# A change to a kernel

A Trainium2 kernel in raw Bass. Each change is traced through the code before it is run; then its result is given, and at the end why.

## The inputs

The reference program's inputs, by name, type and shape:

~~~text
x: float32 [4, 512, 512]
ctx_1024: float32 [4, 512, 256]
L0_xattn_in_proj_w: float32 [512, 256]
L0_xattn_conv_w: float32 [512, 4]
L0_xattn_conv_b: float32 [512]
L0_xattn_x_proj_w: float32 [48, 512]
L0_xattn_dt_proj_w: float32 [512, 16]
L0_xattn_dt_proj_b: float32 [512]
L0_xattn_A_log: float32 [512, 16]
L0_xattn_D: float32 [512]
L0_ffn_wa: float32 [512, 16]
L0_ffn_rg: float32 [16, 512, 256]
L0_ffn_rgb: float32 [16, 256]
L0_ffn_rw1: float32 [16, 512, 256]
L0_ffn_rb1: float32 [16, 256]
L0_ffn_rw2: float32 [16, 256, 512]
L0_ffn_rb2: float32 [16, 512]
L0_ffn_sg: float32 [2, 512, 256]
L0_ffn_sgb: float32 [2, 256]
L0_ffn_sw1: float32 [2, 512, 256]
L0_ffn_sb1: float32 [2, 256]
L0_ffn_sw2: float32 [2, 256, 512]
L0_ffn_sb2: float32 [2, 512]
~~~

## The kernel

This version passes the check below. Parts that the changes do not touch are left out, as marked.

~~~python
from contextlib import ExitStack
import concourse.bass as bass
from concourse import mybir
F32 = mybir.dt.float32
F32R = mybir.dt.float32r
I32 = mybir.dt.int32
U32 = mybir.dt.uint32
ALU = mybir.AluOpType
ACT = mybir.ActivationFunctionType
AX_X = mybir.AxisListType.X
P = 128
BANK = 512
B, L, D = 4, 512, 512
DM, DI, DS, DR, DC = 256, 512, 16, 16, 4
E, SH, F, TOPK = 16, 2, 256, 2
T = B * L
NT = T // P
LT = L // P
EC = DI // P
KC = D // P
MC = DM // P
FC = F // P
STEPS = B * DS
NBLK = (T * TOPK + E * (P - 1)) // P
SLOTS = 4
RING = 4
CROWS = 8
AHEAD = 3
GROUP = NT // 2
XD = DR + 2 * DS
EPS = 1e-5
def kernel_body(nc, x, ctx_t, in_proj_t, conv_w, conv_b, x_proj_t, dt_proj_t, dt_b,
                               a_log, d_skip, wa, r_up, r_b1, r_down, r_b2, s_up, s_bg, s_b1,
                               s_down, s_b2, out):
    xn_dram = nc.dram_tensor("xn_scratch", [T + P, D], F32, kind="Internal").ap()
    cm_dram = nc.dram_tensor("cm_rows", [B, DS, L], F32, kind="Internal").ap()
    with ExitStack() as ctx:
        def sb(name, shape, dt=F32):
            return ctx.enter_context(nc.sbuf_tensor(name, shape, dt))
        def sem(name):
            return ctx.enter_context(nc.semaphore(name))
        ps = ctx.enter_context(nc.psum_tensor("ps", [P, 8, BANK], F32))
        r0 = sb("r0", [P, 10240])
        with ExitStack() as first:
            mem = first.enter_context(nc.sbuf_tensor("mem", [P, 3 * EC * T], F32))
            acc = first.enter_context(nc.sbuf_tensor("acc", [P, NT, DI], F32))
        split = sb("split", [P, 3 * EC * T])
        acc_again = sb("acc_again", [P, NT * DI])
        ru, rd, rt = (mem[:, i * EC * T:(i + 1) * EC * T] for i in range(3))
        split_u, split_d, split_t = (split[:, i * EC * T:(i + 1) * EC * T] for i in range(3))
        def view(region, start, *shape):
            n = 1
            for s in shape:
                n *= s
            v = region[:, start:start + n]
            if len(shape) == 2:
                v = v.rearrange("p (a b) -> p a b", b=shape[1])
            if len(shape) == 3:
                v = v.rearrange("p (a b c) -> p a b c", b=shape[1], c=shape[2])
            return v
# ... lines 61 to 71 left out
        PROJ_BANK = (0, 1, 4, 5)
        DT_BANK = (6, 7)
        TURN_BANK = ((0, 1, 4, 5), (0, 1, 4, 5), (0, 1, 4, 5), (6, 7, 4, 5))
# ... lines 75 to 78 left out
        def on_pool(k):
            return range(EC) if k % 2 else range(EC - 1)
        def pool_units(k):
            return (EC - 1) * k + k // 2
        def vector_units(k):
            return (k + 1) // 2
        A_TILES = range(LT - 1)
        Y_BANK = 4
# ... lines 87 to 89 left out
        SIDE_BANK = (4, 5, 6, 7)
        x_head, x_rest = (tuple(view(split_u, (2 * i + part) * KC * L, KC, L) for i in range(2)) for part in range(2))
        UPS, DOWNS = SH * KC * 2 * F, SH * FC * D
        HALF = UPS // SH // 2
# ... lines 94 to 101 left out
        GATE_BANK = ((0, 1, 2, 3), SIDE_BANK, SIDE_BANK, SIDE_BANK)
        SPLIT_AT = {2 * DS + 8: 0, 2 * DS + 11: 1, 2 * DS + 14: 2, 3 * DS + 1: 3, 3 * DS + 8: 4, 3 * DS + 11: 5}
        def one_pass(ap):
            return ap.bitcast(F32R)
        UP = KC * 2 * F
        up_w = view(r0, 0, SLOTS, UP)
        xg = view(r0, 10240 - RING * D, RING, D)
        B1_AT = EC * T - E // 2 * D
        B2_AT = B1_AT + E * 2 * F
        LATE_AT = B2_AT + E * D
        down_w = view(mem, 0, SLOTS, FC * D).rearrange("p s (c d) -> p s c d", c=FC)
        b2_all = view(mem, B2_AT, E, D)
        xgt = view(split, LATE_AT, 2, D)
        hyt = view(mem, LATE_AT + 4 * D, 2, F)
        b1_all = view(mem, B1_AT, E, 2 * F)
        hb = view(mem, LATE_AT + 2 * D, 2, 2 * F)
        hg = view(mem, LATE_AT + 4 * D + 4 * F, 2, F)
        hy = view(mem, LATE_AT + 4 * D + 6 * F, 2, F)
        ident = sb("ident", [P, P])
        before = sb("before", [P, P])
        ones = sb("ones", [P, P])
        xproj_sb = sb("xproj_sb", [P, EC, XD])
# ... lines 124 to 165 left out
        with ExitStack() as listing:
            blk_val = listing.enter_context(nc.sbuf_tensor("blk_val", [P, 2, GROUP, 2 * NBLK], F32))
        blk_val_again = sb("blk_val_again", [P, 2 * GROUP * 2 * NBLK])
# ... lines 169 to 180 left out
        y_sb = (sg[:, 0], sg[:, 1], sb2_sb[:, 0], sb2_sb[:, 1])
# ... lines 182 to 185 left out
        blk_hot = blk_cmp[:].rearrange("p j e -> p (j e)")[:, 0:GROUP * NBLK].rearrange("p (g j) -> p g j", j=NBLK)
        blk_f = sb("blk_f", [P, NBLK])
        blk_e = sb("blk_e", [P, NBLK], I32)
        blk_new = sb("blk_new", [P, NBLK])
        blk_run = sb("blk_run", [P, NBLK])
        blk_load = sb("blk_load", [P, NBLK], I32)
        blk_slot = sb("blk_slot", [P, NBLK], I32)
        ids = sb("ids", [P, NBLK], U32)
        row_w = sb("row_w", [P, NBLK])
        up_head = view(acc_again, 0, 2, 2 * UP)[:, :, 0:UP]
        up_rest = view(acc_again, 0, 2, 2 * UP)[:, :, UP:2 * UP]
        xgt_rest = view(blk_val_again, 0, 2, D)
        names = """
        waits_passed loaded_first loaded_scan loaded_b1 loaded_b2 loaded_shared loaded_sup loaded_sdown
        ctx_0 ctx_1 ctx_2 ctx_3
        consts_zeroed consts_made dskip_made nega_made
        proj_ready conv_first conv_tap conv_done u_ready
        xd_ready xd_copied bc_ready bc_copied dt_ready relu_made abs_made exp_made onep_made lost_made
        ln_made relu_less delta_ready du_made dut_ready dut_copied_a dut_copied_v
        decay_zeroed decay_ready dbut_made_p dbut_made_a dbu_ready state_ready weighed_p weighed_v y_turned y_drained
        cm_stored cb_0 cb_1 cb_2 cb_3 cb_4 cb_5 cb_6 cb_7
# ... lines 207 to 218 left out
        S = {n: sem(n) for n in names}
        def tile(tensor, t):
            return tensor[:, bass.ds(t, 1)].rearrange("p o n -> p (o n)")
        def since(eng, semaphore, count):
            if not (isinstance(count, int) and count <= 0):
                eng.wait_ge(semaphore, count)
        def wait_apart(eng, semaphore, count):
            eng.wait_ge(semaphore, count)
            eng.sem_inc(S["waits_passed"], 1)
        def up_weights(slot_j):
            return up_w[:, bass.ds(slot_j, 1)].rearrange("p o n -> p (o n)")
        def down_weights(slot_j, fc):
            return down_w[:, bass.ds(slot_j, 1), fc].rearrange("p o d -> p (o d)")
        block = ctx.enter_context(nc.Block())
        ds = bass.ds
        @block.sync
        def _(sp):
            s = S
            sp.dma_start(inp_sb, in_proj_t).then_inc(s["loaded_first"], 16)
            sp.dma_start(convw_sb[:], conv_w).then_inc(s["loaded_first"], 16)
# ... lines 239 to 283 left out
            sp.wait_ge(s["xn_even_stored"], 16 * NT // 2)
            sp.wait_ge(s["xn_odd_stored"], 16 * NT // 2)
            def load(weights, r_weights, loaded, j, r):
                e = sp.value_load(blk_e[0:1, ds(j, 1)], min_val=0, max_val=E - 1)
                new = sp.value_load(blk_load[0:1, ds(j, 1)], min_val=0, max_val=1)
                slot_j = sp.value_load(blk_slot[0:1, ds(j, 1)], min_val=0, max_val=SLOTS - 1)
                sp.dma_start(weights[:, ds(slot_j, 1)], r_weights[ds(e, 1)].rearrange("e p n -> p e n"), cond=new).then_inc(s[f"{loaded}_{r}"], 16)
            def load_up(j, r):
                if not isinstance(j, int) or j >= SLOTS:
                    wait_apart(sp, s["upr_made"], j - SLOTS + 1)
                load(up_w, r_up, "up", j, r)
            def load_down(j, r):
                if not isinstance(j, int) or j >= SLOTS:
                    wait_apart(sp, s["o_ready"], j - SLOTS + 1)
                load(down_w, r_down, "down", j, r)
            for j in range(SLOTS):
                load_up(j, j)
            sp.wait_ge(s["sh_ready"], SH * FC * (B - 1))
            for j in range(SLOTS):
# ... lines 303 to 321 left out
        def _(pool):
# ... lines 323 to 342 left out
            pool.wait_ge(s["consts_made"], 8)
            pool.tensor_scalar(early_f[:], tok_f[:], float(T), 1.0, ALU.subtract, ALU.mult).then_inc(s["consts_made"], 1)
            pool.tensor_scalar(pad_f[:], tok_f[:, 0:1], float(T), 1.0, ALU.add, ALU.mult).then_inc(s["consts_made"], 1)
            pool.wait_ge(s["loaded_scan"], 16 * 5)
            for b in range(B):
                pool.wait_ge(s["u_ready"], EC * (b + 1))
                for ec in range(EC):
                    pool.tensor_scalar(d_u[:, b, ec], u[:, b, ec], dskip_sb[:, ec:ec + 1], 1.0,
                                       ALU.mult, ALU.mult).then_inc(s["dskip_made"], 1)
            def rstd_first(b):
                pool.wait_ge(s["ln1_var"], b + 1)
                since(pool, s["gate_ready"], EC * b)
                pool.tensor_tensor(rstd[:], var_eps[:], minus_half[:], ALU.pow).then_inc(s["ln1_rstd"], 1)
            rstd_first(0)
            pool.wait_ge(s["bc_copied"], B)
            def turned_product(k):
                t = (k // DS) * LT + LT - 1
                pool.wait_ge(s["dut_copied_v"], 2 * (k // DS + 1))
                if k < 2:
                    pool.wait_ge(s["dut_ready"], LT * (k + 1))
                since(pool, s["dbu_ready"], EC * (k - 1))
                pool.tensor_scalar(dbu_t[:, k % 2, LT - 1], du_t[:, t], bc[:, t, DR + k % DS:DR + k % DS + 1],
                                   1.0, ALU.mult, ALU.mult).then_inc(s["dbut_made_p"], 1)
            def weigh(k):
                pool.wait_ge(s[f"cb_{k % CROWS}"], 16 * (k // CROWS + 1))
                for ec in on_pool(k):
                    pool.wait_ge(s["state_ready"], EC * k + 2 * (ec // 2) + 2)
                    pool.tensor_tensor(state[:, k % 2, ec], state[:, k % 2, ec], cb[:, k % CROWS], ALU.mult).then_inc(
                        s["weighed_p"], 1)
            def rest(to, value, head, made):
                pool.tensor_tensor(one_pass(to), value, head, ALU.subtract).then_inc(s[made], 1)
            def weight_rests(c):
                pool.wait_ge(s["wh_made"], c + 1)
                if c < 4:
                    cols = slice(c * HALF, (c + 1) * HALF)
                    rest(sup_rest_all[:, cols], sup_raw[:, cols], sup_head_all[:, cols], "wr_made")
                else:
                    cols = slice((c - 4) * HALF, (c - 3) * HALF)
                    rest(sdown_rest_all[:, cols], sdown_raw[:, cols], sdown_head_all[:, cols], "wr_made")
# ... lines 382 to 395 left out
            def rstd_second(b):
                pool.wait_ge(s["ln2_var"], b + 1)
                pool.tensor_tensor(rstd2[:], var_eps2[:], minus_half[:], ALU.pow).then_inc(s["ln2_rstd"], 1)
            def base(b):
                for lt in range(LT):
                    t = b * LT + lt
                    pool.wait_ge(s["xn_ready"], t + 1)
                    pool.tensor_tensor(acc[:, t], acc[:, t], xn[b % 2][:, lt], ALU.add).then_inc(s["base_xn"], 1)
                    pool.wait_ge(s["base_xn"], t + 1)
                    pool.tensor_tensor(acc[:, t], acc[:, t], sb2_sb[:, 0], ALU.add).then_inc(s["base_ready"], 1)
# ... lines 406 to 416 left out
            def store_base(t):
                pool.wait_ge(s["so_added"], t + 1)
                pool.dma_start(out[t * P:(t + 1) * P, :], acc[:, t]).then_inc(s["early_stored" if t < NT // 2 else "late_stored"], 16)
            for t in range(NT - LT):
                store_base(t)
# ... lines 422 to 425 left out
            def fetch(j):
                pool.indirect_dma_start(out=xg[:, j % RING], out_offset=None, in_=xn_dram,
                                        in_offset=bass.IndirectOffsetOnAxis(ids[:, j:j + 1], 0)).then_inc(
                                            s[f"xg_{j % RING}"], 16)
            for j in range(RING):
# ... lines 431 to 434 left out
            pool.wait_ge(s["early_stored"], 16 * NT // 2)
            pool.wait_ge(s["late_stored"], 16 * NT // 2)
            BEHIND = 4
            for i in range(NBLK + BEHIND):
                if i + RING < NBLK:
                    pool.wait_ge(s["xgt_ready"], i + 1)
                    fetch(i + RING)
                j = i - BEHIND
                if j < 0:
                    continue
                pool.wait_ge(s["yb_ready"], j + 1)
                pool.tensor_scalar(y_sb[j % RING], y_sb[j % RING], row_w[:, j:j + 1], 1.0, ALU.mult, ALU.mult).then_inc(
                    s["y_ready"], 1)
                if j >= 2:
                    pool.wait_ge(s["y_odd" if j % 2 else "y_even"], 16 * (j // 2))
                if 0 < j < 3:
                    pool.wait_ge(s["y_even" if j % 2 else "y_odd"], 16)
                elif j >= 3:
                    landed = pool.value_load(blk_wait[0:1, j:j + 1], min_val=16, max_val=16 * NBLK)
                    wait_apart(pool, s["y_even" if j % 2 else "y_odd"], landed)
                wait_apart(pool, s["y_ready"], j + 1)
                pool.indirect_dma_start(out=out, out_offset=bass.IndirectOffsetOnAxis(ids[:, j:j + 1], 0),
                                        in_=y_sb[j % RING], in_offset=None, compute_op=ALU.add).then_inc(
                                            s["y_odd" if j % 2 else "y_even"], 16)
            pool.wait_ge(s["y_even"], 16 * ((NBLK + 1) // 2))
            pool.wait_ge(s["y_odd"], 16 * (NBLK // 2))
        @block.scalar
        def _(act):
            s = S
            act.preload_act_table(ACT.Silu)
            act.wait_ge(s["loaded_first"], 16 * 3)
            def last_tap(i):
                act.wait_ge(s["proj_ready"], i + 1)
                since(act, s["u_ready"], i - 3)
                act.activation(conv[:, i % 4], ps[:, PROJ_BANK[i % 4]], ACT.Identity, bias=convb_sb[:, i % EC:i % EC + 1],
                               scale=convw_sb[:, i % EC, DC - 1:DC]).then_inc(s["conv_first"], 1)
            def silu(i):
                b, ec = i // EC, i % EC
                act.wait_ge(s["conv_done"], i + 1)
                act.activation(u[:, b, ec], conv[:, i % 4], ACT.Silu).then_inc(s["u_ready"], 1)
            def copy_x_dbl(b):
                act.wait_ge(s["xd_ready"], b + 1)
                act.copy(x_dbl[0:XD, b], ps[0:XD, 2]).then_inc(s["xd_copied"], 1)
            def copy_bc(b):
                act.wait_ge(s["bc_ready"], b + 1)
                act.copy(bc[:, b * LT:(b + 1) * LT].rearrange("p t c -> p (t c)"),
                         ps[:, 3, 0:LT * XD]).then_inc(s["bc_copied"], 1)
            def copies(b, part):
                if part == 1:
                    copy_x_dbl(b)
                if part == 2:
                    copy_bc(b)
            def magnitudes(b, ecs):
                for ec in ecs:
                    act.wait_ge(s["dt_ready"], b * EC + ec + 1)
                    act.activation(e_abs[:, b % 2, ec], ps[:, DT_BANK[ec % 2]], ACT.Abs,
                                   bias=dtb_sb[:, ec:ec + 1]).then_inc(s["abs_made"], 1)
                    act.activation(delta[:, b, ec], ps[:, DT_BANK[ec % 2]], ACT.Relu,
                                   bias=dtb_sb[:, ec:ec + 1]).then_inc(s["relu_made"], 1)
# ... lines 494 to 511 left out
            def exponential(b):
                act.wait_ge(s["abs_made"], EC * (b + 1))
                act.activation(e_abs[:, b % 2], e_abs[:, b % 2], ACT.Exp, scale=-1.0).then_inc(s["exp_made"], 1)
            def logarithm(b):
                act.wait_ge(s["lost_made"], b + 1)
                act.activation(one_e[:, b % 2], one_e[:, b % 2], ACT.Ln).then_inc(s["ln_made"], 1)
            def copy_du(b):
                for lt in range(0, LT, 2):
                    t = b * LT + lt
                    act.wait_ge(s["dut_ready"], t + 1)
                    act.copy(du_t[:, t], ps[:, TURN_BANK[b][lt]]).then_inc(s["dut_copied_a"], 1)
            exponential(0)
            copies(1, 2)
# ... lines 525 to 544 left out
            def decays(k):
                b, n = k // DS, k % DS
                act.wait_ge(s["delta_ready"], b + 1)
                if k < 2:
                    act.wait_ge(s["relu_less"], k + 3)
                for ec in range(EC):
                    since(act, s["state_ready"], EC * (k - 2) + ec + 1)
                    act.activation(decay[:, k % 2, ec, 1:L], delta[:, b, ec, 1:L], ACT.Exp,
                                   scale=nega[:, ec, n:n + 1]).then_inc(s["decay_ready"], 1)
            def turned_products(k):
                act.wait_ge(s["dut_copied_v"], 2 * (k // DS + 1))
                act.wait_ge(s["dut_copied_a"], 2 * (k // DS + 1))
                if k < 2:
                    act.wait_ge(s["dut_ready"], LT * (k + 1))
                since(act, s["dbu_ready"], EC * (k - 1))
                for lt in A_TILES:
                    t = (k // DS) * LT + lt
                    act.activation(dbu_t[:, k % 2, lt], du_t[:, t], ACT.Copy,
                                   scale=bc[:, t, DR + k % DS:DR + k % DS + 1]).then_inc(s["dbut_made_a"], 1)
            def drain(b):
                act.wait_ge(s["y_turned"], EC * DS * (b + 1))
                for lt in range(LT):
                    act.copy(acc[:, b * LT + lt], ps[:, Y_BANK + lt]).then_inc(s["y_drained"], 1)
            def weight_heads(c):
                if c < 4:
                    act.wait_ge(s["loaded_sup"], 16)
                    cols = slice(c * HALF, (c + 1) * HALF)
                    act.copy(one_pass(sup_head_all[:, cols]), sup_raw[:, cols]).then_inc(s["wh_made"], 1)
                else:
                    act.wait_ge(s["loaded_sdown"], 16)
                    cols = slice((c - 4) * HALF, (c - 3) * HALF)
                    act.copy(one_pass(sdown_head_all[:, cols]), sdown_raw[:, cols]).then_inc(s["wh_made"], 1)
            turned_products(0)
            decays(0)
# ... lines 579 to 581 left out
            for k in range(1, STEPS):
# ... lines 583 to 587 left out
                if k == 2 * DS:
                    act.wait_ge(s["loaded_shared"], 16 * 4)
                    act.copy(one_pass(wa_head[:]), wa_raw[:]).then_inc(s["wah_made"], 1)
                if k in SPLIT_AT:
                    weight_heads(SPLIT_AT[k])
            def gates(b):
                act.wait_ge(s["ln1_ready"], b + 1)
                if b == 0:
                    act.wait_ge(s["decay_ready"], EC * STEPS)
                since(act, s["gt_ready"], LT * b)
                for ec in range(EC):
                    act.activation(gates_of[b][:, ec], xb[b % 2][:, ec], ACT.Silu, bias=shift[:, ec:ec + 1],
                                   scale=rstd[:, ec:ec + 1]).then_inc(s["gate_ready"], 1)
            def turn_normed(b):
                for lt in range(LT):
                    t = b * LT + lt
                    act.wait_ge(s["xnt_ready"], t + 1)
                    if b >= 2:
                        act.wait_ge(s["sh_ready"], SH * FC * (b - 1))
                        act.wait_ge(s["scores_ready"], b - 1)
                    act.copy(one_pass(x_head[b % 2][:, :, lt * P:(lt + 1) * P]), ps[:, SIDE_BANK[lt]].rearrange(
                        "p (k n) -> p k n", n=P)).then_inc(s["xnt_copied"], 1)
            def gelu(i):
                q = i % (SH * FC)
                act.wait_ge(s["sh_ready"], i + 1)
                since(act, s["sy_ready"], i - 1)
                act.activation(sg[:, i % 2], ps[:, 2 * (i % 2)], ACT.Gelu,
                               bias=sbg_sb[:, q // FC, q % FC:q % FC + 1]).then_inc(s["sg_ready"], 1)
            def hidden_heads(i):
                q = i % (SH * FC)
                act.wait_ge(s["sy_ready"], i + 1)
                act.copy(one_pass(sy_head[:, q]), sy_raw[:, q]).then_inc(s["syh_made"], 1)
            def copy_scores(b):
                act.wait_ge(s["scores_ready"], b + 1)
                since(act, s["logits_ready"], LT * (b - 1))
                act.copy(scores[b % 2], ps[0:E, SIDE_BANK[1]]).then_inc(s["scores_copied"], 1)
            def copy_logits(first, last):
                act.wait_ge(s["logits_ready"], LT * (last + 1))
                act.copy(aff[:, first * LT:(last + 1) * LT].rearrange("p t e -> p (t e)"),
                         ps[:, SIDE_BANK[0], first * LT * E:(last + 1) * LT * E]).then_inc(s["logits_copied"], 1)
            act.preload_act_table(ACT.Silu)
            gates(0)
# ... lines 630 to 665 left out
            hidden_heads(9)
            for i in range(10, 16):
                gelu(i)
                if i > 10:
                    hidden_heads(i - 1)
            hidden_heads(15)
            def turn_tokens(j, half):
                act.wait_ge(s["xgt_ready"], j + 1)
                since(act, s["h_ready"], j - 1)
                act.copy(one_pass(xgt[:, half]), ps[:, 4 + half]).then_inc(s["xgt_copied"], 1)
            def weight_head(j, r, round_):
                slot_j = act.value_load(blk_slot[0:1, ds(j, 1)], min_val=0, max_val=SLOTS - 1)
                act.wait_ge(s[f"up_{r}"], 16 * (round_ + 1))
                since(act, s["h_ready"], j - 1)
                act.copy(one_pass(up_head[:, r % 2]), up_weights(slot_j)).then_inc(s["uph_made"], 1)
            def hidden_gate(j, half):
                act.wait_ge(s["hb_ready"], j + 1)
                act.activation(hg[:, half], hb[:, half, 0:F], ACT.Gelu).then_inc(s["hg_ready"], 1)
            def turn_hidden(j, half):
                act.wait_ge(s["hyt_ready"], j + 1)
                since(act, s["o_ready"], j - 1)
                act.copy(hyt[:, half], ps[:, 2 + half, 0:F]).then_inc(s["hyt_copied"], 1)
            def step(j, round_, r):
                if not isinstance(j, int) or j + 2 < NBLK:
                    weight_head(j + 2, (r + 2) % RING, round_ + (r + 2) // RING)
                    turn_tokens(j + 2, r % 2)
                hidden_gate(j, r % 2)
                turn_hidden(j, r % 2)
            act.wait_ge(s["blocks_ready"], 3)
            act.wait_ge(s["early_stored"], 16 * NT // 2)
            weight_head(0, 0, 0)
            act.wait_ge(s["so_ready"], NT)
            turn_tokens(0, 0)
            turn_tokens(1, 1)
            act.wait_ge(s["late_stored"], 16 * NT // 2)
            weight_head(1, 1, 0)
            for j in range(RING):
                step(j, 0, j)
            with act.Fori(1, (NBLK - 2) // RING) as jj:
                for r in range(RING):
                    step(RING * jj + r, jj, r)
            for j in range((NBLK - 2) // RING * RING, NBLK):
                step(j, j // RING, j % RING)
        @block.vector
        def _(dve):
            s = S
            for i in range(NT):
                dve.wait_ge(s["conv_first"], i + 1)
                c, ec = conv[:, i % 4], i % EC
                for back in range(1, DC):
                    if back > 1:
                        dve.wait_ge(s["conv_tap"], (DC - 2) * i + back - 1)
                    dve.scalar_tensor_tensor(
                        out=c[:, back:L], in0=ps[:, PROJ_BANK[i % 4], 0:L - back],
                        scalar=convw_sb[:, ec, DC - 1 - back:DC - back], in1=c[:, back:L],
                        op0=ALU.mult, op1=ALU.add).then_inc(s["conv_done" if back == DC - 1 else "conv_tap"], 1)
            def one_and_lost(b):
                e_b, one_b = e_abs[:, b % 2], one_e[:, b % 2]
                dve.wait_ge(s["exp_made"], b + 1)
                since(dve, s["delta_ready"], b - 1)
                dve.tensor_scalar(one_b, e_b, 1.0, None, ALU.add).then_inc(s["onep_made"], 1)
                dve.wait_ge(s["onep_made"], b + 1)
                dve.scalar_tensor_tensor(out=e_b, in0=one_b, scalar=-1.0, in1=e_b, op0=ALU.add,
                                         op1=ALU.subtract).then_inc(s["lost_made"], 1)
            def less_lost(b):
                dve.wait_ge(s["lost_made"], b + 1)
                dve.wait_ge(s["relu_made"], EC * (b + 1))
                dve.tensor_tensor(delta[:, b], delta[:, b], e_abs[:, b % 2], ALU.subtract).then_inc(s["relu_less"], 1)
            def add_logarithm(b):
                d = delta[:, b]
                dve.wait_ge(s["ln_made"], b + 1)
                dve.wait_ge(s["relu_less"], b + 1)
                dve.tensor_tensor(d, one_e[:, b % 2], d, ALU.add).then_inc(s["delta_ready"], 1)
            def delta_u(b):
                dve.wait_ge(s["delta_ready"], b + 1)
                dve.wait_ge(s["xd_ready"], b + 1)
                dve.wait_ge(s["dskip_made"], EC * (b + 1))
                dve.tensor_tensor(u[:, b], delta[:, b], u[:, b], ALU.mult).then_inc(s["du_made"], 1)
            def first_norm(b):
                dve.wait_ge(s["x_odd" if b % 2 else "x_even"], 16 * (b // 2 + 1))
# ... lines 746 to 754 left out
                dve.scalar_tensor_tensor(out=shift[:], in0=meanvar[:, :, 0], scalar=-1.0, in1=rstd[:],
                                         op0=ALU.mult, op1=ALU.mult).then_inc(s["ln1_ready"], 1)
            def copy_du(b):
                for lt in range(1, LT, 2):
                    t = b * LT + lt
                    dve.wait_ge(s["dut_ready"], t + 1)
                    dve.tensor_copy(du_t[:, t], ps[:, TURN_BANK[b][lt]]).then_inc(s["dut_copied_v"], 1)
# ... lines 762 to 781 left out
            for half in range(2):
                dve.memset(decay[:, half, :, 0:1], 0.0).then_inc(s["decay_zeroed"], 1)
            dve.wait_ge(s["decay_zeroed"], 2)
            dve.wait_ge(s["cm_stored"], 16 * B)
            def scans(k):
                half = k % 2
                for ec in range(0, EC, 2):
                    since(dve, s["y_turned"], EC * (k - 2) + ec + 2)
                    dve.wait_ge(s["decay_ready"], EC * k + ec + 2)
                    dve.wait_ge(s["dbu_ready"], EC * k + ec + 2)
                    dve.tensor_tensor_scan(state[:, half, ec:ec + 2].rearrange("p e l -> p (e l)"),
                                           decay[:, half, ec:ec + 2].rearrange("p e l -> p (e l)"),
                                           ps[:, ec:ec + 2].rearrange("p e l -> p (e l)"), 0.0, ALU.mult,
                                           ALU.add).then_inc(s["state_ready"], 2)
            def weigh(k):
                dve.wait_ge(s[f"cb_{k % CROWS}"], 16 * (k // CROWS + 1))
                dve.wait_ge(s["state_ready"], EC * (k + 1))
                dve.tensor_tensor(state[:, k % 2, EC - 1], state[:, k % 2, EC - 1], cb[:, k % CROWS], ALU.mult).then_inc(
                    s["weighed_v"], 1)
            scans(0)
# ... lines 802 to 832 left out
            def token_rests(b):
                for lt in range(LT):
                    t = b * LT + lt
                    dve.wait_ge(s["xnt_copied"], t + 1)
                    cols = slice(lt * P, (lt + 1) * P)
                    dve.tensor_tensor(one_pass(x_rest[b % 2][:, :, cols]), ps[:, SIDE_BANK[lt]].rearrange("p (k n) -> p k n", n=P),
                                      x_head[b % 2][:, :, cols], ALU.subtract).then_inc(s["xr_made"], 1)
            def hidden_rests(i):
                q = i % (SH * FC)
                dve.wait_ge(s["syh_made"], i + 1)
                dve.tensor_tensor(one_pass(sy_rest[:, q]), sy_raw[:, q], sy_head[:, q], ALU.subtract).then_inc(s["syr_made"], 1)
            def hidden_shared(i):
                q = i % (SH * FC)
                dve.wait_ge(s["sg_ready"], i + 1)
                since(dve, s["so_ready"], LT * (i // (SH * FC)))
                dve.scalar_tensor_tensor(out=sy_raw[:, q], in0=ps[:, 2 * (i % 2) + 1],
                                         scalar=sb1_sb[:, q // FC, q % FC:q % FC + 1], in1=sg[:, i % 2],
                                         op0=ALU.add, op1=ALU.mult).then_inc(s["sy_ready"], 1)
            def add_shared(b, tiles):
                for lt in tiles:
                    t = b * LT + lt
                    dve.wait_ge(s["so_ready"], t + 1)
                    dve.wait_ge(s["base_ready"], t + 1)
                    dve.tensor_tensor(acc[:, t], ps[:, 6 + lt % 2], acc[:, t], ALU.add).then_inc(s["so_added"], 1)
# ... lines 857 to 873 left out
            def weigh_pairs():
                dve.tensor_tensor(wsum[:], top[:, :, 0], top[:, :, 1], ALU.add).then_inc(s["wsum_made"], 1)
                dve.wait_ge(s["wsum_made"], 1)
                dve.reciprocal(wsum[:], wsum[:]).then_inc(s["wsum_made"], 1)
                dve.wait_ge(s["wsum_made"], 2)
                for k in range(TOPK):
                    dve.tensor_tensor(weight[:, k], top[:, :, k], wsum[:], ALU.mult).then_inc(s["weights_ready"], 1)
# ... lines 881 to 914 left out
            def spread_pairs(g):
# ... lines 916 to 927 left out
                for o, value in enumerate((slot_id, weight)):
                    dve.tensor_tensor(blk_val[:, g % 2, :, o * NBLK:(o + 1) * NBLK], blk_hot,
                                      value[:, k, tiles].unsqueeze(2).to_broadcast([P, GROUP, NBLK]),
                                      ALU.mult).then_inc(s["blkval_made"], 1)
            def list_ids():
                dve.wait_ge(s["ids_listed"], 1)
                dve.tensor_scalar(ids[:], ps[:, SIDE_BANK[0], 0:NBLK], pad_f[:, 0:1], None, ALU.add).then_inc(s["ids_ready"], 1)
                dve.tensor_copy(row_w[:], ps[:, SIDE_BANK[0], NBLK:2 * NBLK]).then_inc(s["ids_ready"], 1)
            def list_blocks():
                dve.wait_ge(s["blkval_made"], 2 * 2 * TOPK)
# ... lines 938 to 951 left out
                dve.scalar_tensor_tensor(out=blk_wait[:], in0=blk_bar[:], scalar=16.0, in1=half_f[:, 1:NBLK + 1],
                                         op0=ALU.mult, op1=ALU.add).then_inc(s["blocks_ready"], 1)
                dve.tensor_tensor_scan(blk_run[:], ones[:, 0:NBLK], blk_new[:], -1.0, ALU.mult, ALU.add).then_inc(s["run_made"], 1)
                dve.wait_ge(s["run_made"], 1)
                rounds = (E - 1) // SLOTS
# ... lines 957 to 962 left out
                dve.scalar_tensor_tensor(out=blk_slot[:], in0=blk_f[:], scalar=-float(SLOTS), in1=blk_run[:],
                                         op0=ALU.mult, op1=ALU.add).then_inc(s["blocks_ready"], 1)
            every, early, late = range(LT), range(LT // 2), range(LT // 2, LT)
            gate_and_add(0, every)
# ... lines 967 to 1021 left out
            for i in range(12, 16):
                hidden_shared(i)
                hidden_rests(i)
            dve.wait_ge(s["blocks_ready"], 3)
            def expert_of(j):
                return dve.value_load(blk_e[0:1, ds(j, 1)], min_val=0, max_val=E - 1)
            def weight_rest(j, half):
                slot_j = dve.value_load(blk_slot[0:1, ds(j, 1)], min_val=0, max_val=SLOTS - 1)
                dve.wait_ge(s["uph_made"], j + 1)
                dve.tensor_tensor(one_pass(up_rest[:, half]), up_weights(slot_j), up_head[:, half],
                                  ALU.subtract).then_inc(s["upr_made"], 1)
            def token_rest(j, half):
                dve.wait_ge(s["xgt_copied"], j + 1)
                dve.tensor_tensor(one_pass(xgt_rest[:, half]), ps[:, 4 + half], xgt[:, half],
                                  ALU.subtract).then_inc(s["xgr_made"], 1)
            def hidden_bias(j, half):
                e = expert_of(j)
                dve.wait_ge(s["h_ready"], j + 1)
                since(dve, s["hg_ready"], j - 1)
                since(dve, s["hy_ready"], j - 1)
                dve.tensor_tensor(hb[:, half], ps[:, half], tile(b1_all, e), ALU.add).then_inc(s["hb_ready"], 1)
            def hidden(j, half):
                since(dve, s["hyt_ready"], j - 1)
                dve.wait_ge(s["hg_ready"], j + 1)
                dve.wait_ge(s["hb_ready"], j + 1)
                dve.tensor_tensor(hy[:, half], hg[:, half], hb[:, half, F:2 * F], ALU.mult).then_inc(s["hy_ready"], 1)
            def add_bias(j, r, round_):
                e = expert_of(j)
                if not isinstance(j, int) or j >= RING:
                    wait_apart(dve, s["y_odd" if r % 2 else "y_even"], 16 * (RING // 2 * round_ + r // 2 - 1))
                dve.wait_ge(s["o_ready"], j + 1)
                dve.tensor_tensor(y_sb[r], ps[:, 6 + r % 2], tile(b2_all, e), ALU.add).then_inc(s["yb_ready"], 1)
            def step(j, round_, r):
                hidden_bias(j, r % 2)
                if not isinstance(j, int) or 0 < j < NBLK - 1:
                    token_rest(j + 1, (r + 1) % 2)
                if not isinstance(j, int) or j >= 2:
                    add_bias(j - 2, (r - 2) % RING, round_ + (r - 2) // RING)
                hidden(j, r % 2)
                if not isinstance(j, int) or j + 2 < NBLK:
                    weight_rest(j + 2, r % 2)
            weight_rest(0, 0)
            add_shared(3, every)
            token_rest(0, 0)
            token_rest(1, 1)
            weight_rest(1, 1)
            for j in range(2 * RING):
                if j == 0:
                    dve.wait_ge(s["loaded_b1"], 16 * 2)
                if j == 2:
                    dve.wait_ge(s["loaded_b2"], 16 * 2)
                step(j, j // RING, j % RING)
            with dve.Fori(2, (NBLK - 2) // RING) as jj:
                for r in range(RING):
                    step(RING * jj + r, jj, r)
# ... lines 1077 to 1081 left out
        def _(pe):
            s = S
            def project_in(b):
                pe.wait_ge(s[f"ctx_{b}"], 16)
                for ec in range(EC):
                    i = b * EC + ec
                    since(pe, s["conv_done"], i - 3)
                    for mc in range(MC):
                        mm = pe.matmul(ps[:, PROJ_BANK[i % 4]], inp_sb[:, mc, ec * P:(ec + 1) * P],
                                       ctx_sb[:, mc, b * L:(b + 1) * L], start=(mc == 0), stop=(mc == MC - 1))
                    mm.then_inc(s["proj_ready"], 1)
            def project_x(b):
                pe.wait_ge(s["u_ready"], EC * (b + 1))
                since(pe, s["xd_copied"], b)
                for ec in range(EC):
                    mm = pe.matmul(ps[0:XD, 2], xproj_sb[:, ec, :], u[:, b, ec],
                                   start=(ec == 0), stop=(ec == EC - 1))
                mm.then_inc(s["xd_ready"], 1)
            def turn_bc(b):
                pe.wait_ge(s["xd_copied"], b + 1)
                since(pe, s["bc_copied"], b)
                for i in range(LT):
                    mm = pe.transpose(ps[:, 3, i * XD:(i + 1) * XD], x_dbl[0:XD, b, i * P:(i + 1) * P], ident[0:XD, 0:XD])
                mm.then_inc(s["bc_ready"], 1)
            def project_dt(b):
                pe.wait_ge(s["xd_copied"], b + 1)
                for ec in range(EC):
                    since(pe, s["relu_made"], EC * b + ec - 1)
                    pe.matmul(ps[:, DT_BANK[ec % 2]], dtproj_sb[:, ec * P:(ec + 1) * P], x_dbl[0:DR, b],
                              start=True, stop=True).then_inc(s["dt_ready"], 1)
            def turn_du(b):
                pe.wait_ge(s["du_made"], b + 1)
                if b == B - 1:
                    pe.wait_ge(s["relu_made"], EC * B)
                for lt in range(LT):
                    t = b * LT + lt
                    since(pe, s["dut_copied_v" if lt % 2 else "dut_copied_a"], 2 * (b - 1) + lt // 2 + 1)
                    for ec in range(EC):
                        mm = pe.transpose(ps[:, TURN_BANK[b][lt], ec * P:(ec + 1) * P], u[:, b, ec, lt * P:(lt + 1) * P], ident[:])
                    mm.then_inc(s["dut_ready"], 1)
# ... lines 1122 to 1145 left out
            def products(k, ecs):
                pe.wait_ge(s["dbut_made_p"], k + 1)
                pe.wait_ge(s["dbut_made_a"], len(A_TILES) * (k + 1))
                for ec in ecs:
                    since(pe, s["state_ready"], EC * (k - 1) + ec + 1)
                    for lt in range(LT):
                        mm = pe.transpose(ps[:, ec, lt * P:(lt + 1) * P], dbu_t[:, k % 2, lt, ec * P:(ec + 1) * P], ident[:])
                    mm.then_inc(s["dbu_ready"], 1)
            def seed(b):
                pe.wait_ge(s["dskip_made"], EC * (b + 1))
                if b == 0:
                    pe.wait_ge(s["dut_copied_a"], NT // 2)
                    pe.wait_ge(s["dut_copied_v"], NT // 2)
                for lt in range(LT):
                    since(pe, s["y_drained"], LT * (b - 1) + lt + 1)
                    for ec in range(EC):
                        pe.matmul(ps[:, Y_BANK + lt, ec * P:(ec + 1) * P], d_u[:, b, ec, lt * P:(lt + 1) * P], ident[:],
                                  is_transpose=True, start=(ec == 0), stop=False)
# ... lines 1164 to 1216 left out
            def split_product(to, operands, first=True, last=True):
                n = len(operands)
                for i, (l_head, l_rest, r_head, r_rest) in enumerate(operands):
                    pe.matmul(to, one_pass(l_head), one_pass(r_head), start=(first and i == 0), stop=False)
                    pe.matmul(to, one_pass(l_head), one_pass(r_rest), start=False, stop=False)
                    mm = pe.matmul(to, one_pass(l_rest), one_pass(r_head), start=False,
                                   stop=(last and i == n - 1))
                return mm
            def logits(b):
                pe.wait_ge(s["xr_made"], LT * (b + 1))
                if b + 1 < B:
                    pe.wait_ge(s["gated"], LT * (b + 2))
                split_product(ps[0:E, SIDE_BANK[1]],
                              [(wa_head[:, kc], wa_rest[:, kc], x_head[b % 2][:, kc], x_rest[b % 2][:, kc])
                               for kc in range(KC)]).then_inc(s["scores_ready"], 1)
            def turn_logits(b):
                pe.wait_ge(s["scores_copied"], b + 1)
                if b == 2:
                    pe.wait_ge(s["xr_made"], LT * B)
                for lt in range(LT):
                    t = b * LT + lt
                    pe.transpose(ps[:, SIDE_BANK[0], t * E:(t + 1) * E], scores[b % 2][:, lt * P:(lt + 1) * P],
                                 ident[0:E, 0:E]).then_inc(s["logits_ready"], 1)
# ... lines 1240 to 1267 left out
            def count_and_rank():
                pe.wait_ge(s["member_made"], 1)
                for t in range(NT):
                    mm = pe.matmul(ps[:, SIDE_BANK[0], 0:E], one_pass(ones[:]), one_pass(member[:, t]), start=(t == 0), stop=(t == NT - 1))
                mm.then_inc(s["count_ready"], 1)
                pe.matmul(ps[:, SIDE_BANK[1], 0:NT * E], one_pass(before[:]), one_pass(member[:].rearrange("p t e -> p (t e)")), start=True, stop=False)
                for t in range(NT - 1):
                    mm = pe.matmul(ps[:, SIDE_BANK[1], (t + 1) * E:NT * E], one_pass(ones[:]),
                                   one_pass(member[:, t:t + 1]).to_broadcast([P, NT - 1 - t, E]), start=False, stop=(t == NT - 2))
                mm.then_inc(s["rank_ready"], 1)
            def list_pairs(g):
                pe.wait_ge(s["rowhot_made"], g + 1)
                pe.wait_ge(s["blkval_made"], 2 * (g + 1))
                if g == 0:
                    pe.wait_ge(s["cnt_made"], 1)
                for i in range(GROUP):
                    mm = pe.matmul(ps[:, SIDE_BANK[0], 0:2 * NBLK], row_hot[:, g % 2, i], blk_val[:, g % 2, i],
                                   start=(g == 0 and i == 0), stop=(g == 2 * TOPK - 1 and i == GROUP - 1))
                mm.then_inc(s["ids_listed" if g == 2 * TOPK - 1 else "group_listed"], 1)
# ... lines 1287 to 1328 left out
            up_shared(15)
            down_shared(3)
            pe.wait_ge(s["blocks_ready"], 3)
            pe.wait_ge(s["sy_ready"], SH * FC * B)
            pe.wait_ge(s["ids_ready"], 2)
            pe.wait_ge(s["so_added"], NT)
            def turn_tokens(j, r, round_):
                pe.wait_ge(s[f"xg_{r}"], 16 * (round_ + 1))
                since(pe, s["xgr_made"], j - 1)
                for kc in range(KC):
                    mm = pe.transpose(ps[:, 4 + r % 2, kc * P:(kc + 1) * P], xg[:, r, kc * P:(kc + 1) * P], ident[:])
                mm.then_inc(s["xgt_ready"], 1)
            def up(j, r):
                pe.wait_ge(s["xgr_made"], j + 1)
                pe.wait_ge(s["upr_made"], j + 1)
                since(pe, s["hb_ready"], j - 1)
                split_product(ps[:, r % 2], [(xgt[:, r % 2, kc * P:(kc + 1) * P], xgt_rest[:, r % 2, kc * P:(kc + 1) * P],
                                              up_head[:, r % 2, kc * 2 * F:(kc + 1) * 2 * F],
                                              up_rest[:, r % 2, kc * 2 * F:(kc + 1) * 2 * F])
                                             for kc in range(KC)]).then_inc(s["h_ready"], 1)
            def turn_hidden(j, r):
                pe.wait_ge(s["hy_ready"], j + 1)
                since(pe, s["hyt_copied"], j - 1)
                for fc in range(FC):
                    mm = pe.transpose(ps[:, 2 + r % 2, fc * P:(fc + 1) * P], hy[:, r % 2, fc * P:(fc + 1) * P], ident[:])
                mm.then_inc(s["hyt_ready"], 1)
            def down(j, r, round_):
                slot_j = pe.value_load(blk_slot[0:1, ds(j, 1)], min_val=0, max_val=SLOTS - 1)
                pe.wait_ge(s["hyt_copied"], j + 1)
                pe.wait_ge(s[f"down_{r}"], 16 * (round_ + 1))
                since(pe, s["yb_ready"], j - 1)
                for fc in range(FC):
                    mm = pe.matmul(ps[:, 6 + r % 2], hyt[:, r % 2, fc * P:(fc + 1) * P], down_weights(slot_j, fc),
                                   start=(fc == 0), stop=(fc == FC - 1))
                mm.then_inc(s["o_ready"], 1)
            def step(j, round_, r):
                up(j + 1, (r + 1) % RING)
                turn_hidden(j, r)
                if not isinstance(j, int) or j + 3 < NBLK:
                    turn_tokens(j + 3, (r + 3) % RING, round_ + (r + 3) // RING)
                if not isinstance(j, int) or j >= 1:
                    down(j - 1, (r - 1) % RING, round_ + (r - 1) // RING)
# ... lines 1371 to 1388 left out
def _columns(v, n):
    return v.reshape(n, P).T
def _rows(w, n):
    import numpy as np
    w = w.reshape(*w.shape[:-2], n, P, w.shape[-1])
    return np.swapaxes(w, -3, -2)
def kernel(**inputs):
# ... lines 1396 to 1423 left out
    for name, a in laid.items():
        a = np.ascontiguousarray(a)
        arrays[f"in_{name}"] = a
        args.append(nc.dram_tensor(f"in_{name}", a.shape, mybir.dt.from_np(a.dtype), kind="ExternalInput").ap())
    out = nc.dram_tensor("out", [T + P, D], F32, kind="ExternalOutput").ap()
# ... lines 1429 to 1432 left out
~~~

## The check

Each version is built for the chip and then run in the instruction-level simulator with its race detector on. The run must end, and the outputs must be finite and agree with the reference within bounds. A version can fail by a data race, a semaphore race, a deadlock, NaN or inf, wrong values, a read of memory that it has not written, or a refusal by the build. The simulator fills memory that was never written with NaN and refuses most reads of bytes that still belong to an earlier tile.

## Change 1, to the kernel above

~~~diff
--- before.py
+++ after.py
@@ -26,6 +26,7 @@
 RING = 4
 CROWS = 8
 AHEAD = 3
+KSPLIT = 2
 GROUP = NT // 2
 XD = DR + 2 * DS
 EPS = 1e-5
@@ -111,7 +112,7 @@
         LATE_AT = B2_AT + E * D
         down_w = view(mem, 0, SLOTS, FC * D).rearrange("p s (c d) -> p s c d", c=FC)
         b2_all = view(mem, B2_AT, E, D)
-        xgt = view(split, LATE_AT, 2, D)
+        xgt = view(mem, LATE_AT, 2, D)
         hyt = view(mem, LATE_AT + 4 * D, 2, F)
         b1_all = view(mem, B1_AT, E, 2 * F)
         hb = view(mem, LATE_AT + 2 * D, 2, 2 * F)
@@ -192,9 +193,11 @@
         blk_slot = sb("blk_slot", [P, NBLK], I32)
         ids = sb("ids", [P, NBLK], U32)
         row_w = sb("row_w", [P, NBLK])
-        up_head = view(acc_again, 0, 2, 2 * UP)[:, :, 0:UP]
-        up_rest = view(acc_again, 0, 2, 2 * UP)[:, :, UP:2 * UP]
-        xgt_rest = view(blk_val_again, 0, 2, D)
+        UPS_SPLIT = KSPLIT * 2 * F
+        up_head = view(acc_again, 0, 2, UPS_SPLIT)
+        up_rest = view(acc_again, 2 * UPS_SPLIT, 2, UPS_SPLIT)
+        xgt_head = view(blk_val_again, 0, 2, KSPLIT * P)
+        xgt_rest = view(blk_val_again, 2 * KSPLIT * P, 2, KSPLIT * P)
         names = """
         waits_passed loaded_first loaded_scan loaded_b1 loaded_b2 loaded_shared loaded_sup loaded_sdown
         ctx_0 ctx_1 ctx_2 ctx_3
@@ -225,8 +228,8 @@
         def wait_apart(eng, semaphore, count):
             eng.wait_ge(semaphore, count)
             eng.sem_inc(S["waits_passed"], 1)
-        def up_weights(slot_j):
-            return up_w[:, bass.ds(slot_j, 1)].rearrange("p o n -> p (o n)")
+        def up_weights(slot_j, first, last):
+            return up_w[:, bass.ds(slot_j, 1), first * 2 * F:last * 2 * F].rearrange("p o n -> p (o n)")
         def down_weights(slot_j, fc):
             return down_w[:, bass.ds(slot_j, 1), fc].rearrange("p o d -> p (o d)")
         block = ctx.enter_context(nc.Block())
@@ -290,7 +293,7 @@
                 sp.dma_start(weights[:, ds(slot_j, 1)], r_weights[ds(e, 1)].rearrange("e p n -> p e n"), cond=new).then_inc(s[f"{loaded}_{r}"], 16)
             def load_up(j, r):
                 if not isinstance(j, int) or j >= SLOTS:
-                    wait_apart(sp, s["upr_made"], j - SLOTS + 1)
+                    wait_apart(sp, s["h_ready"], j - SLOTS + 1)
                 load(up_w, r_up, "up", j, r)
             def load_down(j, r):
                 if not isinstance(j, int) or j >= SLOTS:
@@ -442,9 +445,7 @@
                 j = i - BEHIND
                 if j < 0:
                     continue
-                pool.wait_ge(s["yb_ready"], j + 1)
-                pool.tensor_scalar(y_sb[j % RING], y_sb[j % RING], row_w[:, j:j + 1], 1.0, ALU.mult, ALU.mult).then_inc(
-                    s["y_ready"], 1)
+                pool.wait_ge(s["y_ready"], j + 1)
                 if j >= 2:
                     pool.wait_ge(s["y_odd" if j % 2 else "y_even"], 16 * (j // 2))
                 if 0 < j < 3:
@@ -452,7 +453,6 @@
                 elif j >= 3:
                     landed = pool.value_load(blk_wait[0:1, j:j + 1], min_val=16, max_val=16 * NBLK)
                     wait_apart(pool, s["y_even" if j % 2 else "y_odd"], landed)
-                wait_apart(pool, s["y_ready"], j + 1)
                 pool.indirect_dma_start(out=out, out_offset=bass.IndirectOffsetOnAxis(ids[:, j:j + 1], 0),
                                         in_=y_sb[j % RING], in_offset=None, compute_op=ALU.add).then_inc(
                                             s["y_odd" if j % 2 else "y_even"], 16)
@@ -672,12 +672,13 @@
             def turn_tokens(j, half):
                 act.wait_ge(s["xgt_ready"], j + 1)
                 since(act, s["h_ready"], j - 1)
-                act.copy(one_pass(xgt[:, half]), ps[:, 4 + half]).then_inc(s["xgt_copied"], 1)
+                act.copy(one_pass(xgt_head[:, half]), ps[:, 4 + half, 0:KSPLIT * P]).then_inc(s["xgt_copied"], 1)
+                act.copy(xgt[:, half, KSPLIT * P:D], ps[:, 4 + half, KSPLIT * P:D]).then_inc(s["xgt_copied"], 1)
             def weight_head(j, r, round_):
                 slot_j = act.value_load(blk_slot[0:1, ds(j, 1)], min_val=0, max_val=SLOTS - 1)
                 act.wait_ge(s[f"up_{r}"], 16 * (round_ + 1))
                 since(act, s["h_ready"], j - 1)
-                act.copy(one_pass(up_head[:, r % 2]), up_weights(slot_j)).then_inc(s["uph_made"], 1)
+                act.copy(one_pass(up_head[:, r % 2]), up_weights(slot_j, 0, KSPLIT)).then_inc(s["uph_made"], 1)
             def hidden_gate(j, half):
                 act.wait_ge(s["hb_ready"], j + 1)
                 act.activation(hg[:, half], hb[:, half, 0:F], ACT.Gelu).then_inc(s["hg_ready"], 1)
@@ -685,20 +686,24 @@
                 act.wait_ge(s["hyt_ready"], j + 1)
                 since(act, s["o_ready"], j - 1)
                 act.copy(hyt[:, half], ps[:, 2 + half, 0:F]).then_inc(s["hyt_copied"], 1)
+            def block_result(j, r):
+                act.wait_ge(s["yb_ready"], j + 1)
+                act.activation(y_sb[r], y_sb[r], ACT.Copy, scale=row_w[:, ds(j, 1)]).then_inc(s["y_ready"], 1)
             def step(j, round_, r):
                 if not isinstance(j, int) or j + 2 < NBLK:
                     weight_head(j + 2, (r + 2) % RING, round_ + (r + 2) // RING)
                     turn_tokens(j + 2, r % 2)
                 hidden_gate(j, r % 2)
+                if not isinstance(j, int) or j >= 2:
+                    block_result(j - 2, (r - 2) % RING)
                 turn_hidden(j, r % 2)
             act.wait_ge(s["blocks_ready"], 3)
             act.wait_ge(s["early_stored"], 16 * NT // 2)
             weight_head(0, 0, 0)
+            weight_head(1, 1, 0)
             act.wait_ge(s["so_ready"], NT)
             turn_tokens(0, 0)
             turn_tokens(1, 1)
-            act.wait_ge(s["late_stored"], 16 * NT // 2)
-            weight_head(1, 1, 0)
             for j in range(RING):
                 step(j, 0, j)
             with act.Fori(1, (NBLK - 2) // RING) as jj:
@@ -706,6 +711,8 @@
                     step(RING * jj + r, jj, r)
             for j in range((NBLK - 2) // RING * RING, NBLK):
                 step(j, j // RING, j % RING)
+            for j in range(NBLK - 2, NBLK):
+                block_result(j, j % RING)
         @block.vector
         def _(dve):
             s = S
@@ -1028,11 +1035,11 @@
             def weight_rest(j, half):
                 slot_j = dve.value_load(blk_slot[0:1, ds(j, 1)], min_val=0, max_val=SLOTS - 1)
                 dve.wait_ge(s["uph_made"], j + 1)
-                dve.tensor_tensor(one_pass(up_rest[:, half]), up_weights(slot_j), up_head[:, half],
+                dve.tensor_tensor(one_pass(up_rest[:, half]), up_weights(slot_j, 0, KSPLIT), up_head[:, half],
                                   ALU.subtract).then_inc(s["upr_made"], 1)
             def token_rest(j, half):
-                dve.wait_ge(s["xgt_copied"], j + 1)
-                dve.tensor_tensor(one_pass(xgt_rest[:, half]), ps[:, 4 + half], xgt[:, half],
+                dve.wait_ge(s["xgt_copied"], 2 * j + 1)
+                dve.tensor_tensor(one_pass(xgt_rest[:, half]), ps[:, 4 + half, 0:KSPLIT * P], xgt_head[:, half],
                                   ALU.subtract).then_inc(s["xgr_made"], 1)
             def hidden_bias(j, half):
                 e = expert_of(j)
@@ -1061,10 +1068,10 @@
                 if not isinstance(j, int) or j + 2 < NBLK:
                     weight_rest(j + 2, r % 2)
             weight_rest(0, 0)
+            weight_rest(1, 1)
             add_shared(3, every)
             token_rest(0, 0)
             token_rest(1, 1)
-            weight_rest(1, 1)
             for j in range(2 * RING):
                 if j == 0:
                     dve.wait_ge(s["loaded_b1"], 16 * 2)
@@ -1335,17 +1342,24 @@
             def turn_tokens(j, r, round_):
                 pe.wait_ge(s[f"xg_{r}"], 16 * (round_ + 1))
                 since(pe, s["xgr_made"], j - 1)
+                since(pe, s["xgt_copied"], 2 * (j - 1))
                 for kc in range(KC):
                     mm = pe.transpose(ps[:, 4 + r % 2, kc * P:(kc + 1) * P], xg[:, r, kc * P:(kc + 1) * P], ident[:])
                 mm.then_inc(s["xgt_ready"], 1)
             def up(j, r):
+                slot_j = pe.value_load(blk_slot[0:1, ds(j, 1)], min_val=0, max_val=SLOTS - 1)
+                pe.wait_ge(s["xgt_copied"], 2 * (j + 1))
                 pe.wait_ge(s["xgr_made"], j + 1)
                 pe.wait_ge(s["upr_made"], j + 1)
                 since(pe, s["hb_ready"], j - 1)
-                split_product(ps[:, r % 2], [(xgt[:, r % 2, kc * P:(kc + 1) * P], xgt_rest[:, r % 2, kc * P:(kc + 1) * P],
+                split_product(ps[:, r % 2], [(xgt_head[:, r % 2, kc * P:(kc + 1) * P], xgt_rest[:, r % 2, kc * P:(kc + 1) * P],
                                               up_head[:, r % 2, kc * 2 * F:(kc + 1) * 2 * F],
                                               up_rest[:, r % 2, kc * 2 * F:(kc + 1) * 2 * F])
-                                             for kc in range(KC)]).then_inc(s["h_ready"], 1)
+                                             for kc in range(KSPLIT)], last=False)
+                for kc in range(KSPLIT, KC):
+                    mm = pe.matmul(ps[:, r % 2], xgt[:, r % 2, kc * P:(kc + 1) * P], up_weights(slot_j, kc, kc + 1),
+                                   start=False, stop=(kc == KC - 1))
+                mm.then_inc(s["h_ready"], 1)
             def turn_hidden(j, r):
                 pe.wait_ge(s["hy_ready"], j + 1)
                 since(pe, s["hyt_copied"], j - 1)
~~~

### Trace

1. Hunks in order.
- `KSPLIT = 2` is new.
- `xgt` moves from `split` to `mem`, at the same offset.
- `up_head` and `up_rest` shrink and are repacked in `acc_again`. `xgt_head` is new and shares `blk_val_again` with `xgt_rest`.
- `up_weights` takes a chunk range.
- `load_up` waits on `h_ready` in place of `upr_made`.
- Pool loses its `tensor_scalar` on `y_sb` and waits once on `y_ready`.
- ACT `turn_tokens` makes two copies from bank 4+half, with two increments of `xgt_copied`. `weight_head` covers two chunks. `block_result` is new. The `late_stored` wait goes and `weight_head(1, 1, 0)` moves up.
- DVE `weight_rest` and `token_rest` are narrowed, the latter waiting `2 * j + 1`. `weight_rest(1, 1)` moves up.
- PE `turn_tokens` and `up` gain waits, and `up` gains a slot load and two plain fp32 matmuls.

2. Layout in `mem`. `B1_AT` = 8192-4096 = 4096, `B2_AT` = 12288, `LATE_AT` = 20480. `xgt` takes 20480..21504, `hb` 21504..22528, `hyt` 22528..23040, `hg` 23552..24064, `hy` 24064..24576. There is no overlap. The bytes equal those of the old `xgt`, and the first write still follows `act.wait_ge(s["so_ready"], NT)`. Only columns 256..511 of each half are written, and PE reads only kc = 2 and 3, which are those columns.

3. Layout in `acc_again`. `UPS_SPLIT` = 1024, so heads take 0..2048 and rests 2048..4096. An `acc` tile is 512 wide, so these are tiles 0..7. Is dropping `late_stored` safe? `early_stored` at 128 covers tiles 0..7, ACT still waits for it, and DVE's rests follow through `uph_made`. `add_shared(3, every)` touches 6144..8191. That closes the removal.

4. Layout in `blk_val_again`. NBLK = 6128//128 = 47 and the buffer has 1504 columns. Heads take 0..512, rests 512..1024. ACT now writes here: could `list_pairs` still be reading? ACT waits `xgt_ready`. PE issues that only after `ids_ready` 2, and DVE raises that after `ids_listed`. The reads are finished.

5. Slot reuse in `up_w`. At j = 4, SP waits for `h_ready` 1. A new expert at j reuses a slot whose last block is at most j-4. Block 0's `up` waited for `upr_made`, which followed `uph_made`, so all three readers are done. For a middle j = 20 the count is 17, hence block 16 finished. PE's raw read of the loaded weights is ordered after the DMA through ACT's `up_{r}` wait, `uph_made` and `upr_made`.

6. The slice `up_w[:, ds(slot_j, 1), kc*512:(kc+1)*512]` merges a size-1 dimension with 512 columns, as `down_weights` does with its fc stride. The moving operand is [128, 512] and the output is one bank. The group opens with start on the first fp32r product, continues through six of them, then closes on the plain product kc = 3. The accumulation is consistent.

7. Deadlock. Take ACT step j = 2: `weight_head(4)` and `turn_tokens(4)` need `h_ready` 3 and `xgt_ready` 5, both from PE step 1. `block_result(0)` needs `yb_ready` 1, from DVE step 2 before `hidden(2)`. That needs `o_ready` 1, from `down(0)` in PE step 1, which needs `hyt_copied` 1 from ACT step 0. PE `turn_tokens(4)` needs `xgt_copied` 6, from ACT step 0, and `xgr_made` 3, from DVE step 1. No cycle appears. A middle j shifts these numbers alike. At the end `block_result(45)` and `(46)` follow the loop; the DVE tail supplying `yb_ready` 46 and 47 is left out.

8. Startup. DVE `weight_rest(1, 1)` before `add_shared(3)` needs `uph_made` 2. ACT reaches both heads before its `so_ready` wait, so tile 12..15 additions are not needed first. PE's exact prologue is left out.

9. `y_sb`. ACT scales slot r after `yb_ready`, Pool scatters after `y_ready` j+1, and DVE rewrites the slot only after the landed count for j-4. `row_w` was written before `ids_ready` 2, which PE passed before `xgt_ready`. The `scale=row_w[:, ds(j, 1)]` operand has a register-held address inside the Fori; the Trainium skill does not say whether a pointer scalar may, so a small doubt remains over the build.

10. `xgt_copied` counts 2 per block on one FIFO engine. PE `turn_tokens(2)` waits 2, both copies of block 0; `up(0)` waits 2. WAR on `xgt_head` is held by `h_ready` j-1, since `up(j-2)` waited for `xgr_made`. These counts agree.

11. What does DVE wait for? `dve.wait_ge(s["xgt_copied"], 2 * j + 1)` for j = 0 passes at 1. ACT has then completed `act.copy(one_pass(xgt_head...), ps[:, 4 + half, 0:KSPLIT * P])` only. Its next instruction reads `ps[:, 4 + half, KSPLIT * P:D]`, with no wait on DVE. DVE reads `ps[:, 4 + half, 0:KSPLIT * P]` at the same time. For j = 0 both are in bank 4, for j = 1 in bank 5, on all 128 partitions. Does another wait separate them? DVE's `token_rest` has no other wait, and `token_rest(1)` passes at 3 likewise, while the second copy of block 1 brings 4. For j = 20 the threshold is 41 and the second copy brings 42. Nothing orders the pair.

12. Does a read against a read matter? The Trainium skill's PSUM page ("PSUM bank collisions raise a hardware error") says it does: ScalarE and VectorE reads of one bank and quadrant collide even at disjoint columns, with wrong data. The earlier code waited for the sole ACT copy of the bank before DVE read it, so this overlap is new. Whether the detector reports two reads is not settled by the printed lines. A byte-level detector would see nothing, as neither writes.

13. Weighing. Memory reuse, counts and progress close. The unordered pair in bank 4+half is the one unmet ordering, present for every block and first met in `token_rest(0, 0)`. The build doubt over the dynamic scale ranks below it. The forecast is a PSUM bank conflict between ACT's second token copy and DVE's `token_rest`, held with moderate confidence because both sides only read.

Verdict before the run: it fails with a data race (chance of passing: 47 in 100).

### Result

The version failed with a data race.

~~~text
PsumBankConflict: PSUM bank conflict (core 0): DVE READ(ps) and the earlier Activation READ(ps) both use PSUM bank 4, partitions 0-31, and nothing orders them: the earlier instruction is Activation instruction #637 and engine DVE is only synchronized with Activation instructions through #636.
Prior Instruction I-4567 : ACT TensorCopy out=[dt.float32@mem_set+20736:[[24576, 128], [1, 256]]] in=[dt.float32@ps_set+2304:[[4096, 128], [1, 256]]]  update:S[xgt_copied]++1
Current Instruction I-6253 : DVE TensorTensor wait:S[xgt_copied]>=1 out=[dt.float32r@blk_val_again_set+512:[[1504, 128], [1, 256]]] in=[dt.float32@ps_set+2048:[[4096, 128], [1, 256]], dt.float32@blk_val_again_set:[[1504, 128], [1, 256]]] op=AluOpType.subtract  update:S[xgr_made]++1
~~~

## Trying a fix

Step 11 found this fault: Activation #637 is the second copy of `turn_tokens(0, 0)` (offset +2304), and `token_rest(0, 0)`, waiting for `xgt_copied` >= 1, knows only #636. One repair is to order that read of bank 4 before DVE's, so the wait counts both copies.

~~~diff
--- before.py
+++ after.py
@@ -1039,5 +1039,5 @@
                                   ALU.subtract).then_inc(s["upr_made"], 1)
             def token_rest(j, half):
-                dve.wait_ge(s["xgt_copied"], 2 * j + 1)
+                dve.wait_ge(s["xgt_copied"], 2 * (j + 1))
                 dve.tensor_tensor(one_pass(xgt_rest[:, half]), ps[:, 4 + half, 0:KSPLIT * P], xgt_head[:, half],
                                   ALU.subtract).then_inc(s["xgr_made"], 1)
~~~

With `2 * (j + 1)` both ACT reads of bank 4 + half end before DVE reads it, for every block. PE's next write there already waits for `xgr_made` and `xgt_copied`. The second copy follows the first on ACT with no wait between, so no new cycle arises. What remains is a fault that the first one hid, likely around the moved weight heads or the scaling of `y_sb`; that risk is small. Chance of passing: 86 in 100.

The patched version passed the check.

The run confirms that the new threshold cures the fault in the check; the patched version was not run on a chip. The patch gives up the overlap of ACT's second copy with DVE's rest for blocks 0 and 1; later blocks already had that order. It also makes the waits for `xgt_copied` in PE's `turn_tokens` and `up` redundant, since `xgr_made` now implies them.

## Why change 1 failed

The Trainium skill's PSUM page gives the rule: two engines on one bank and 32-partition quadrant must be ordered, even for two reads at disjoint columns. Before the change, ACT made one copy per block, and `j + 1` waited for it. Where such reads overlap on a chip, that page measures a `PSUM_COLLISION`, and colliding readers mostly get wrong data. This kernel was not run on a chip.

The trace in hindsight. The forecast of the fault was right. Step 11 decided it for blocks 0 and 1, and step 12 applied the bank rule to two reads. Step 11 is false for j = 20, and so is step 13's "present for every block". From block 2 on another wait orders the pair: DVE's `hidden(j - 2)` waits for `hg_ready` j-1 before `token_rest(j)`, and ACT raises that count in `hidden_gate(j - 2)`, after both copies of `turn_tokens(j)`. For j = 20 this is `hg_ready` 19. For block 46 this assumes that the left-out DVE tail calls the same `step`. Only blocks 0 and 1, whose rests are made before the loop, lack the order.

Step 12's doubt whether the detector reports two reads is settled: it does. Step 9's doubt over `scale=row_w[:, ds(j, 1)]` is settled for the build, since the patched version keeps that line and passes. Step 7 left out the DVE tail and step 8 the PE prologue; the pass shows that both supply what the check needs.

To carry over. When one PSUM evacuation is split into several counted copies, check that every access by another engine to the same bank and quadrant is ordered, directly or through other waits, before or after each of those copies, even if it needs only the first copy's data and both engines only read.
